# A change to a kernel

A Trainium2 kernel in raw Bass. Each change is traced through the code before it is run; then its result is given, and at the end why.

## The inputs

From the reference program:

~~~python
kernel_name = 'mk_rec_standalone_d1_rec_r8_ede5ce'
_drawn_inputs = setup_inputs
def setup_inputs(seed: int=0):
    np.random.seed(seed)
    _w = jnp.asarray
    def _rec_inputs():
        import jax
        import jax.numpy as jnp
        _rk = jax.random.key(seed)
        r_mask = jax.random.randint(jax.random.fold_in(_rk, 1), (512, 200), 0, 2, jnp.int32)
        return r_mask
    r_mask = _rec_inputs()
    def _L0_rec_setup():
        import jax, jax.numpy as jnp
        import numpy as np
        B, S, D = (512, 200, 64)
        POS_DIM = 2
        H1, H2 = (80, 40)
        NEG_INF = -1000000000.0
        key = jax.random.key(seed)
        ks = jax.random.split(key, 12)
        scale = lambda fan_in: 1.0 / np.sqrt(fan_in)
        return {'sequence_emb': jax.random.normal(ks[0], (B, S, D), dtype=jnp.float32), 'target_emb': jax.random.normal(ks[1], (B, D), dtype=jnp.float32), 'mask': jax.random.randint(ks[2], (B, S), 0, 2, dtype=jnp.int32), 'pos_emb': jax.random.normal(ks[3], (S, POS_DIM), dtype=jnp.float32) * 0.02, 'proj_w': jax.random.normal(ks[4], (D + POS_DIM, D), dtype=jnp.float32) * scale(D + POS_DIM), 'proj_b': jnp.zeros((D,), dtype=jnp.float32), 'w1': jax.random.normal(ks[5], (4 * D, H1), dtype=jnp.float32) * scale(4 * D), 'b1': jnp.zeros((H1,), dtype=jnp.float32), 'w2': jax.random.normal(ks[6], (H1, H2), dtype=jnp.float32) * scale(H1), 'b2': jnp.zeros((H2,), dtype=jnp.float32), 'w3': jax.random.normal(ks[7], (H2, 1), dtype=jnp.float32) * scale(H2), 'b3': jnp.zeros((1,), dtype=jnp.float32)}
    _L0_rec_all = _L0_rec_setup()
    _L0_rec_in = {k: v for k, v in _L0_rec_all.items() if k in ('sequence_emb', 'target_emb', 'pos_emb', 'proj_w', 'proj_b', 'w1', 'b1', 'w2', 'b2', 'w3', 'b3')}
    del _L0_rec_all
    return {'r_mask': r_mask, 'L0_rec_sequence_emb': _L0_rec_in['sequence_emb'], 'L0_rec_target_emb': _L0_rec_in['target_emb'], 'L0_rec_pos_emb': _L0_rec_in['pos_emb'], 'L0_rec_proj_w': _L0_rec_in['proj_w'], 'L0_rec_proj_b': _L0_rec_in['proj_b'], 'L0_rec_w1': _L0_rec_in['w1'], 'L0_rec_b1': _L0_rec_in['b1'], 'L0_rec_w2': _L0_rec_in['w2'], 'L0_rec_b2': _L0_rec_in['b2'], 'L0_rec_w3': _L0_rec_in['w3'], 'L0_rec_b3': _L0_rec_in['b3']}
def setup_inputs(seed=0):
    import zlib
    import numpy as np
    out = dict(_drawn_inputs(seed))
    spreads = {'L0_rec_proj_b': (0.0, 2.0), 'L0_rec_b1': (0.0, 2.0), 'L0_rec_b2': (0.0, 2.0)}
    factors = {'L0_rec_pos_emb': 64.0}
    for name, (base, spread) in spreads.items():
        noise = np.random.default_rng([zlib.crc32(name.encode()), seed]).standard_normal(out[name].shape)
        drawn = base * np.exp(spread * noise) if base else spread * noise
        out[name] = jnp.asarray(drawn.astype(out[name].dtype))
    for name, factor in factors.items():
        out[name] = (out[name] * factor).astype(out[name].dtype)
    return out
~~~

## The kernel

This version passes the check below. Lines that stand in the diff are not repeated here, as marked.

~~~python
import concourse.bass as bass
from concourse import mybir
from contextlib import ExitStack
def din_attention_program(nc, r_mask, seq, target, pos_emb, proj_w, proj_b, w1, b1, w2, b2, w3, b3, out):
    fp32 = mybir.dt.float32
    i32 = mybir.dt.int32
    ALU = mybir.AluOpType
    ACT = mybir.ActivationFunctionType
    AX = mybir.AxisListType
    B, S, D = seq.shape
    H1, H2 = w2.shape
    POS = pos_emb.shape[1]
    P = 128
    Q = B // P
    NP = S // 2
    NQ = S // 4
    NGRP = S // 8
    BLK = 16
    NBLK = -(-S // BLK)
    TILE = 32
    NT = P // TILE
    PPT = BLK // 2 // NT
# ... lines 23 to 33 stand in the diff
        return steps_of(c) // 2
    def last_pair(c):
        return (c * BLK + steps_of(c)) // 2 - 1
    def block_of_last_group(g):
        c = g * 8 // BLK
        return c if 0 <= g < NGRP and 4 * g + 3 == last_pair(c) else None
    L2_LAG, L3_LAG, ST_LAG = 1, 2, 3
    END = NGRP + ST_LAG
    seq_v = seq.rearrange("(q p) s d -> p q s d", p=P)
    seq_sq = seq.rearrange("(r k) (m i) (h d) -> i h r k m d", r=TILE, i=2, h=2)
    mask_v = r_mask.rearrange("(q p) s -> p q s", p=P)
    tgt_v = target.rearrange("(q p) d -> p q d", p=P)
    out_v = out.rearrange("(q p) d -> p q d", p=P)
    ctx = ExitStack()
    with ctx:
        ctx.enter_context(nc.allow_non_contiguous_dma(reason="squares of 32 features, small vectors, the position table"))
        def sb(name, shape, dt=fp32):
            return ctx.enter_context(nc.sbuf_tensor(name, shape, dt))
        def ps(name, n=512):
            return ctx.enter_context(nc.psum_tensor(name, [P, n], fp32))
        def sem(name):
            return ctx.enter_context(nc.semaphore(name))
        seq_sb = [sb(f"seq_sb{r}", [P, Q, BLK, D]) for r in range(RING)]
        squares = [sb(f"squares{r}", [P, SQ, 4, TILE]) for r in range(SQRING)]
        mask_i = sb("mask_i", [P, Q, S], i32)
        tgt_sb = sb("tgt_sb", [P, Q, D])
        pos_t = sb("pos_t", [POS, S])
        proj_t2 = sb("proj_t2", [D, 2, D])
        proj_p2 = sb("proj_p2", [POS, 2, D])
        proj_b2 = sb("proj_b2", [P, 1])
        w1_sb = sb("w1_sb", [P, 4, H1])
        w1a, w1b, w1c, w1d = (w1_sb[:, n, :] for n in range(4))
        b1_a = sb("b1_a", [1, 2, HALF])
        b1_b = sb("b1_b", [1, 8, HB])
        w2_raw = sb("w2_raw", [H1, H2])
        w2_two = sb("w2_two", [P, H2])
        b2_2 = sb("b2_2", [P, 1])
        w3_2 = sb("w3_2", [P, 1])
        b3_sb = sb("b3_sb", [P, 1])
        ident = sb("ident", [P, P])
        ones = sb("ones", [P, 1])
        first_act = sb("first_act", [P, 1])
        w_seq = sb("w_seq", [P, H1])
        wB = sb("wB", [P, 3, 2, HB])
        w_tgt2 = sb("w_tgt2", [P, P])
        tgt_t = sb("tgt_t", [D, 512])
        T2 = sb("T2", [P, 512])
        P_t = sb("P_t", [D, S])
        P_pair = sb("P_pair", [P, NP])
        UA = sb("UA", [P, 512])
        UB = sb("UB", [P, 512])
        b1_2 = sb("b1_2", [P, 2])
        VA = sb("VA", [P, S])
        VB = sb("VB", [P, NGRP])
        w2s = sb("w2s", [H1, 2, HALF])
        w2A = sb("w2A", [P, HALF])
        w2B = sb("w2B", [P, 2, HALF])
        repeat = sb("repeat", [H1, 8, HB])
        parity = sb("parity", [P, 2, 1])
        w3s = sb("w3s", [P, PPT, TILE])
        bias2 = sb("bias2", [P, 1])
        bias3 = sb("bias3", [P, 1])
        X1 = [sb(f"X1_{r}", [P, 4, 512]) for r in range(NX // 4)]
        X2 = [sb(f"X2_{r}", [P, 512]) for r in range(NX)]
        HidA = [sb(f"HidA{r}", [P, 2, 512]) for r in range(NZA)]
        HidB = [sb(f"HidB{r}", [P, 512]) for r in range(NZB)]
        G = [sb(f"G{r}", [P, 512]) for r in range(NG)]
# ... lines 101 to 109 stand in the diff
        pA = ps("pA", 1024)
        pL3, pST = pA[:, 0:512], pA[:, 512:1024]
        pB = ps("pB")
        pT = ps("pT")
        pL2 = [ps(f"pL2{i}") for i in range(4)]
        s_seq = [sem(f"seq_loaded{r}") for r in range(RING)]
# ... lines 116 to 122 stand in the diff
        s_mask = sem("mask_loaded")
        s_zero = sem("columns_cleared")
        s_set = sem("gpsimd_setup")
        s_pset = sem("tensor_setup")
        s_vset = sem("vector_setup")
        s_aset = sem("scalar_setup")
        s_x1 = sem("quad_transposed")
        s_x2 = sem("products_written")
        s_l1a = sem("layer1_first_units_done")
        s_l1b = sem("layer1_last_units_done")
        s_za = sem("targets_added_first_units")
        s_zb = sem("targets_added_last_units")
        s_ha = sem("hidden1_first_units_done")
        s_hb = sem("hidden1_last_units_done")
        s_l2 = sem("layer2_done")
        s_g = sem("hidden2_done")
        s_l3 = sem("layer3_done")
        s_rows = sem("rows_copied")
        s_st = sem("scores_transposed")
        s_fill = sem("scores_preset")
        s_soft = sem("softmax_step")
        s_exp = sem("exp_done")
        s_mix = sem("block_read")
        s_tree = sem("sum_step")
        s_sum = sem("block_summed")
        s_exp_v = sem("exp_for_vector_done")
        s_part = sem("vector_sum_step")
# ... lines 150 to 164 stand in the diff
            queue.dma_start(squares[g % SQRING][j * TILE:(j + 1) * TILE, :, :, :],
                            seq_sq[i, h, :, :, 4 * g:4 * g + 4, :]).then_inc(s_sq[g % SQRING], 16)
        @block.sync
# ... lines 168 to 179 stand in the diff
            for h in range(2):
                sp.dma_start(b2_2[h * HALF:h * HALF + H2, :], b2.rearrange("(h a) -> h a", a=1)).then_inc(s_late, 16)
                sp.dma_start(w3_2[h * HALF:h * HALF + H2, :], w3).then_inc(s_late, 16)
            sp.dma_start(b3_sb[:, :], b3.rearrange("(a b) -> a b", a=1).to_broadcast([P, 1])).then_inc(s_late, 16)
            for g in range(2, NGRP):
                if g >= SQRING:
                    sp.wait_ge(s_x1, 2 * (g - SQRING) + 2)
                for j in range(4):
# ... lines 188 to 200 stand in the diff
                  .then_inc(s_seq[c % RING], 16)
            sp.wait_ge(s_fin, 2)
            sp.dma_start(out_v, result[:, :, :]).then_inc(s_out, 16)
            sp.wait_ge(s_out, 16)
# ... lines 205 to 220 stand in the diff
            for h in range(2):
                act.dma_start(w2_two[h * HALF:(h + 1) * HALF, :], w2[0:HALF, :]).then_inc(s_w2, 16)
            def first_units(u):
                act.wait_ge(s_za, u + 1)
                for i in range(2):
                    h = HidA[u % NZA][:, i, :]
                    last = nc.scalar.activation(h, h, ACT.Tanh, scale=0.5, bias=VA[:, 4 * u + i:4 * u + i + 1])
                last.then_inc(s_ha, 1)
            def second_layer(p):
                act.wait_ge(s_l2, p // 4 + 1)
                if p >= NG:
                    act.wait_ge(s_l3, (p - NG) * 2 // BLK + 1)
                if p == 0:
                    act.wait_ge(s_vset, BIAS_SET)
                nc.scalar.activation(G[p % NG][:, :], pL2[p % 4][:, :], ACT.Tanh, scale=0.5, bias=bias2[:, 0:1])\
                  .then_inc(s_g, 1)
            for n in range(END):
                g = n - L2_LAG
                if 0 <= g < NGRP:
                    act.wait_ge(s_zb, g + 1)
                    nc.scalar.activation(HidB[g % NZB][:, :], HidB[g % NZB][:, :], ACT.Tanh, scale=0.5,
                                         bias=VB[:, g:g + 1]).then_inc(s_hb, 1)
                if n < NGRP:
                    first_units(2 * n)
                if 0 <= g < NGRP:
                    for j in range(4):
                        second_layer(4 * g + j)
                c = block_of_last_group(n - L3_LAG)
                if c is not None:
                    act.wait_ge(s_l3, c + 1)
                    if c > 0:
                        act.wait_ge(s_st, c)
                    nc.scalar.activation(rows[:, :].rearrange("p (r k) -> p r k", k=SQ), pL3.rearrange("p (k r) -> p r k", r=TILE), ACT.Identity, bias=bias3[:, 0:1]).then_inc(s_rows, 1)
                if n < NGRP:
                    first_units(2 * n + 1)
# ... lines 256 to 269 stand in the diff
            pe.wait_ge(s_set, 2)
# ... lines 271 to 297 stand in the diff
                  .then_inc(s_pset, 1)
            def setup_layer2():
                pe.wait_ge(s_vset, V_SET)
                pe.wait_ge(s_set, 3)
                pe.wait_ge(s_w2, 16 * N_W2)
                nc.tensor.matmul(pL2[2][:, 0:H2], repeat[HALF:H1, :, :].rearrange("k a m -> k (a m)"),
                                 w2_raw[HALF:H1, :], start=True, stop=True).then_inc(s_pset, 1)
                pe.wait_ge(s_vset, W3_SET)
                nc.tensor.matmul(pL2[1][:, 0:1], w2s[:, :, :].rearrange("k a m -> k (a m)"), ones[0:H1, :],
                                 start=True, stop=True)
                nc.tensor.matmul(pL2[1][:, 8:9], w3s[0:H2, 0, 0:1].to_broadcast([H2, P]), ones[0:H2, :],
                                 start=True, stop=True).then_inc(s_pset, 1)
            def x1(p):
                return X1[p // 4 % 2][:, p % 4, :]
            def x2(p):
                return X2[p % NX][:, :]
            def layer1_first(u):
                pe.wait_ge(s_x2, 2 * u + 2)
                if u >= 1:
                    pe.wait_ge(s_za, u)
                for w, x in ((w_seq[:, 0:HALF], x1), (w1_sb[:, 3, 0:HALF], x2)):
                    for k in range(2):
                        for i in range(2):
                            half = slice(i * D, (i + 1) * D)
                            last = nc.tensor.matmul(pA[k * HALF:(k + 1) * HALF, i * 512:(i + 1) * 512], w[half, :],
                                                    x(2 * u + k)[half, :], start=(x is x1), stop=(x is x2))
                last.then_inc(s_l1a, 1)
            def layer1_last(g):
                if g >= 1:
                    pe.wait_ge(s_zb, g)
                for n, x in ((0, x1), (1, x2)):
                    for j in range(4):
                        last = nc.tensor.matmul(pB[32 * j:32 * j + 32, :], wB_2d(n), x(4 * g + j),
                                                start=(n == 0), stop=(n == 1))
                last.then_inc(s_l1b, 1)
            def layer2_first(g):
                if g >= 1:
                    pe.wait_ge(s_g, 4 * g)
                else:
                    pe.wait_ge(s_vset, BIAS_SET)
                for k in range(2):
                    u = 2 * g + k
                    pe.wait_ge(s_ha, u + 1)
                    for i in range(2):
                        for r in range(2):
                            half = slice(r * HALF, (r + 1) * HALF)
                            nc.tensor.matmul(pL2[2 * k + r][i * HALF:(i + 1) * HALF, :], w2A[half, :],
                                             HidA[u % NZA][half, i, :], start=True, stop=False)
            def layer2_last(g):
                pe.wait_ge(s_hb, g + 1)
                for j in range(4):
                    quarter = slice(32 * j, 32 * j + 32)
                    last = nc.tensor.matmul(pL2[j][:, :], w2B[quarter, :, :].rearrange("k a m -> k (a m)"),
                                            HidB[g % NZB][quarter, :], start=False, stop=True)
                last.then_inc(s_l2, 1)
            def layer3(c, quads):
                pe.wait_ge(s_za, quads)
                if c > 0:
                    pe.wait_ge(s_rows, c)
                pe.wait_ge(s_g, last_pair(c) + 1)
                per = pairs_of(c) // NT
                for k in range(per):
                    for j in range(NT):
                        p = c * BLK // 2 + j * per + k
                        last = nc.tensor.matmul(pL3[j * TILE:(j + 1) * TILE, :], w3s[:, k, :], G[p % NG][:, :],
                                                start=(k == 0), stop=(k == per - 1))
                last.then_inc(s_l3, 1)
            def transpose_scores(c, quads):
                pe.wait_ge(s_za, quads)
                if c > 0:
                    pe.wait_ge(s_soft, SOFT * c)
                pe.wait_ge(s_rows, c + 1)
# ... lines 370 to 378 stand in the diff
                    if c is not None:
                        pe.wait_ge(s_rows, c + 1)
                    c = block_of_last_group(n - 1 - ST_LAG)
# ... lines 382 to 387 stand in the diff
                if n < NGRP:
                    layer1_first(2 * n + 1)
                if n == 0:
                    setup_layer2()
                if 0 <= g < NGRP:
                    layer2_last(g)
                c = block_of_last_group(n - ST_LAG)
                if c is not None:
                    transpose_scores(c, min(2 * n + 2, NQ))
                c = block_of_last_group(n - L3_LAG)
                if c is not None:
                    layer3(c, min(2 * n + 2, NQ))
                if n < NGRP:
                    layer1_last(n)
        @block.gpsimd
        def _(pool):
            nc.gpsimd.memset(ones[:, :], 1.0)
            nc.gpsimd.memset(ident[:, :], 0.0).then_inc(s_set, 1)
            pool.wait_ge(s_set, 1)
            nc.gpsimd.affine_select(out=ident[:, :], in_=ident[:, :], compare_op=ALU.not_equal, fill=1.0, base=0,
                                    pattern=[[-1, P]], channel_multiplier=1).then_inc(s_set, 1)
            pool.wait_ge(s_set, 2)
            nc.gpsimd.tensor_copy(repeat[HALF:H1, :, :], ident[HALF:H1, HALF:H1].unsqueeze(1).to_broadcast([HB, 8, HB]))\
              .then_inc(s_set, 1)
            pool.wait_ge(s_set, 3)
            for r in range(2):
                nc.gpsimd.memset(masked[r][:, :, 1:BLK + 1], NEG_INF).then_inc(s_fill, 1)
            nc.gpsimd.memset(acc[:, :, :], 0.0).then_inc(s_tree, 1)
# ... lines 416 to 422 stand in the diff
                    pool.wait_ge(s_tree, steps)
                else:
# ... lines 425 to 431 stand in the diff
                nc.gpsimd.tensor_copy(mix[:, 0:k, 0:n, D], e[:, 0:k, 1:n + 1]).then_inc(s_tree, 1)
                nc.gpsimd.tensor_tensor(acc[:, 0:k, :], acc[:, 0:k, :], e[:, 0:k, 0:1].to_broadcast([P, k, D + 1]),
                                        ALU.mult).then_inc(s_tree, 1)
                steps += 2
                pool.wait_ge(s_mix, c + 1)
                while n > 1:
                    n //= 2
                    pool.wait_ge(s_tree, steps)
                    nc.gpsimd.tensor_tensor(mix[:, 0:k, 0:n, :], mix[:, 0:k, 0:n, :], mix[:, 0:k, n:2 * n, :], ALU.add)\
                      .then_inc(s_tree, 1)
                    steps += 1
                pool.wait_ge(s_tree, steps)
                nc.gpsimd.tensor_tensor(acc[:, 0:k, :], acc[:, 0:k, :], mix[:, 0:k, 0, :], ALU.add).then_inc(s_sum, 1)
        @block.vector
        def _(dve):
            nc.vector.memset(b2_2[:, :], 0.0)
            nc.vector.memset(w3_2[:, :], 0.0).then_inc(s_zero, 1)
            nc.vector.memset(wB[:, :, :, :], 0.0).then_inc(s_zero, 1)
            nc.vector.memset(w2s[:, :, :], 0.0)
            nc.vector.memset(w2A[:, :], 0.0)
            nc.vector.memset(w2B[:, :, :], 0.0)
            nc.vector.memset(w3s[:, :, :], 0.0)
            nc.vector.memset(masked[0][:, :, 0:1], LOWEST)
            def transpose_quad(u):
                g, k = divmod(u, 2)
                dve.wait_ge(s_sq[g % SQRING], 64 * (g // SQRING + 1))
                if g >= 2:
                    dve.wait_ge(s_l1b, g - 1)
                nc.vector.transpose(X1[g % 2][:, 2 * k:2 * k + 2, :],
                                    squares[g % SQRING][:, :, 2 * k:2 * k + 2, :].rearrange("p k m d -> p m k d"))\
                  .then_inc(s_x1, 1)
            def products(u):
                dve.wait_ge(s_x1, u + 1)
                for p in (2 * u, 2 * u + 1):
                    if p >= NX:
                        dve.wait_ge(s_l1b, (p - NX) // 4 + 1)
                    nc.vector.scalar_tensor_tensor(out=X2[p % NX][:, :], in0=pT[:, :], scalar=P_pair[:, p:p + 1],
                                                   in1=X1[p // 4 % 2][:, p % 4, :], op0=ALU.add, op1=ALU.mult)\
                      .then_inc(s_x2, 1)
# ... lines 471 to 483 stand in the diff
                nc.vector.tensor_tensor(w_tgt2[half, :].rearrange("p (n h) -> p n h", n=n),
                                        w1_sb[half, 0, h0:h1].unsqueeze(1).to_broadcast([D, n, h1 - h0]),
                                        w1_sb[half, 2, h0:h1].unsqueeze(1).to_broadcast([D, n, h1 - h0]), ALU.add)
            nc.vector.tensor_tensor(w_seq[:, :], w1b, w1c, ALU.subtract)
            dve.wait_ge(s_zero, 2)
            for h in range(2):
                half = slice(h * D, (h + 1) * D)
                nc.vector.tensor_tensor(wB[half, 0, h, :], w1_sb[half, 1, HALF:H1], w1_sb[half, 2, HALF:H1],
                                        ALU.subtract)
                nc.vector.tensor_copy(wB[half, 1, h, :], w1_sb[half, 3, HALF:H1])
# ... lines 494 to 529 stand in the diff
                                        ALU.add).then_inc(s_zero, 1)
                dve.wait_ge(s_zero, 3)
                dve.wait_ge(s_pset, W2_MM)
                for i in range(2):
                    nc.vector.tensor_scalar(w2B[:, i, 0:H2], pL2[2][:, 0:H2], parity[:, i, :], 0.5, ALU.mult, ALU.mult)
                dve.wait_ge(s_pset, SUM_MM)
                nc.vector.tensor_scalar(bias2[:, :], pL2[1][:, 0:1], b2_2[:, 0:1], 0.5, ALU.add, ALU.mult)
# ... lines 537 to 561 stand in the diff
                x = n // NT
                scores = pST.rearrange("p (q j x) -> p q j x", q=Q, j=NT)[:, :, :, 0:x]
                dve.wait_ge(s_st, c + 1)
                dve.wait_ge(s_fill, c + 1)
                if c == 0:
                    dve.wait_ge(s_mask, 16)
                nc.vector.copy_predicated(
                    masked[c % 2][:, :, 1:n + 1].rearrange("p q (j x) -> p q j x", j=NT),
                    mask_i[:, :, c * BLK:c * BLK + n].rearrange("p q (j x) -> p q j x", j=NT),
                    scores).then_inc(s_soft, 1)
                dve.wait_ge(s_soft, SOFT * c + 1)
                nc.vector.tensor_reduce(new_max, masked[c % 2][:, :, 0:n + 1], AX.X, ALU.max).then_inc(s_soft, 1)
                dve.wait_ge(s_soft, SOFT * c + 2)
                if c >= 2:
                    dve.wait_ge(s_exp, c - 1)
                nc.vector.tensor_tensor(shifted[c % 2][:, :, 0:n + 1], masked[c % 2][:, :, 0:n + 1],
                                        new_max.to_broadcast([P, Q, n + 1]), ALU.subtract).then_inc(s_soft, 1)
                nc.vector.tensor_copy(masked[(c + 1) % 2][:, :, 0:1], new_max).then_inc(s_soft, 1)
            def targets_first(u):
                dve.wait_ge(s_l1a, u + 1)
                if u >= NZA:
                    dve.wait_ge(s_l2, (u - NZA) // 2 + 1)
                nc.vector.tensor_tensor(HidA[u % NZA][:, :, :], pA[:, :].rearrange("p (i b) -> p i b", i=2),
                                        UA[:, :].unsqueeze(1).to_broadcast([P, 2, 512]), ALU.add).then_inc(s_za, 1)
            def targets_last(g):
                dve.wait_ge(s_l1b, g + 1)
# ... lines 588 to 594 stand in the diff
                if n + 1 < NGRP:
# ... lines 596 to 601 stand in the diff
                if n < NGRP:
                    targets_first(2 * n + 1)
                if n == 0:
# ... lines 605 to 617 stand in the diff
            nc.vector.tensor_tensor(result[:, :, :], acc[:, :, 0:D], inv[:, :, :].to_broadcast([P, Q, D]), ALU.mult)\
              .then_inc(s_fin, 1)
_INS = ['r_mask', 'L0_rec_sequence_emb', 'L0_rec_target_emb', 'L0_rec_pos_emb', 'L0_rec_proj_w', 'L0_rec_proj_b',
        'L0_rec_w1', 'L0_rec_b1', 'L0_rec_w2', 'L0_rec_b2', 'L0_rec_w3', 'L0_rec_b3']
def kernel(**inputs):
    import numpy as _np
    import concourse.bacc as _bacc
    from concourse import mybir as _mybir
    from concourse.bass_utils import run_bass_kernel_spmd as _run
    nc = _bacc.Bacc("TRN2", target_bir_lowering=False, num_devices=1)
    arrays, args = {}, []
    for name in _INS:
        a = _np.ascontiguousarray(inputs[name])
        arrays[f"in_{name}"] = a
        args.append(nc.dram_tensor(f"in_{name}", a.shape, _mybir.dt.from_np(a.dtype), kind="ExternalInput").ap())
    b, _, d = inputs['L0_rec_sequence_emb'].shape
    out = nc.dram_tensor("out_dram", (b, d), _mybir.dt.float32, kind="ExternalOutput").ap()
    din_attention_program(nc, *args, out)
    r = _run(nc, [arrays], core_ids=[0])
    return r.results[0]["out_dram"]
~~~

## The check

Each version is built for the chip and then run in the instruction-level simulator with its race detector on. The run must end, and the outputs must be finite and agree with the reference within bounds. A version can fail by a data race, a semaphore race, a deadlock, NaN or inf, wrong values, a read of memory that it has not written, or a refusal by the build. The simulator fills memory that was never written with NaN and refuses most reads of bytes that still belong to an earlier tile.

## Change 1, to the kernel above

~~~diff
--- before.py
+++ after.py
@@ -23,11 +23,12 @@
     SQ = B // TILE
     HALF = 64
     HB = H1 - HALF
-    SHARED = NBLK - 2
-    QP = Q // 2
+    SHARED = NBLK - 3
+    KEPT = {SHARED: 2, SHARED + 1: 1, SHARED + 2: 1}
+    MOST = Q - min(KEPT.values())
     NEG_INF = -1000000000.0
     LOWEST = -3.0e38
-    NX, NZA, NZB, NG, RING, SQRING = 8, 4, 2, 12, 2, 4
+    NX, NZA, NZB, NG, NE, RING, SQRING = 8, 4, 2, 12, 3, 2, 4
     def steps_of(c):
         return min(BLK, S - c * BLK)
     def pairs_of(c):
@@ -101,9 +102,9 @@
         rows = sb("rows", [P, 512])
         masked = [sb(f"masked{r}", [P, Q, BLK + 1]) for r in range(2)]
         shifted = [sb(f"shifted{r}", [P, Q, BLK + 1]) for r in range(2)]
-        E = [sb(f"E{r}", [P, Q, BLK + 1]) for r in range(2)]
+        E = [sb(f"E{r}", [P, Q, BLK + 1]) for r in range(NE)]
         mix = sb("mix", [P, Q, BLK, D + 1])
-        mix_v = sb("mix_v", [P, Q - QP, BLK, D])
+        mix_v = sb("mix_v", [P, MOST * D * BLK])
         acc = sb("acc", [P, Q, D + 1])
         inv = sb("inv", [P, Q, 1])
         result = sb("result", [P, Q, D])
@@ -116,7 +117,9 @@
         s_sq = [sem(f"squares_loaded{r}") for r in range(SQRING)]
         s_tgt = sem("target_loaded")
         s_proj = sem("projection_loaded")
+        s_pos = sem("positions_loaded")
         s_w1 = sem("w1_loaded")
+        s_pb = sem("projection_bias_loaded")
         s_small = sem("first_biases_loaded")
         s_w2 = sem("w2_loaded")
         s_late = sem("w3_and_biases_loaded")
@@ -150,15 +153,16 @@
         s_fin = sem("final_step")
         s_out = sem("output_stored")
         SOFT = 4
-        TGT_T, P_SET, W_SET, B1_SET, V_SET, W2_SET, W3_SET, U_SET, BIAS_SET = range(1, 10)
-        TGT_TR, P_MM, T_MM, B1_MM, V_MM, U_MM, W2_MM, SUM_MM = range(1, 9)
-        N_PROJ, N_W1, N_SMALL, N_W2, N_LATE = 3, 2, 4, 3, 5
-        shared_bank = {SHARED: pB, SHARED + 1: pT}
+        TGT_T, W_SET, P_SET, U_SET, B1_SET, V_SET, W2_SET, W3_SET, BIAS_SET = range(1, 10)
+        TGT_TR, T_MM, P_MM, U_MM, V_MM, B1_MM, W2_MM, SUM_MM = range(1, 9)
+        N_W1, N_SMALL, N_W2, N_LATE = 2, 2, 3, 5
+        shared_bank = {SHARED: pT, SHARED + 1: pB, SHARED + 2: pL2[0]}
         def exp_v(c):
-            w = steps_of(c) + 1
-            return shared_bank[c][:, 0:(Q - QP) * w].rearrange("p (q x) -> p q x", q=Q - QP)
+            w, k = steps_of(c) + 1, Q - KEPT[c]
+            return shared_bank[c][:, 0:k * w].rearrange("p (q x) -> p q x", q=k)
         def part_v(c):
-            return shared_bank[c][:, 256:256 + (Q - QP) * (D + 1)].rearrange("p (q d) -> p q d", q=Q - QP)
+            k = Q - KEPT[c]
+            return shared_bank[c][:, 256:256 + k * (D + 1)].rearrange("p (q d) -> p q d", q=k)
         block = ctx.enter_context(nc.Block())
         def load_squares(queue, g, j):
             i, h = divmod(j, 2)
@@ -168,12 +172,12 @@
         def _(sp):
             sp.dma_start(tgt_sb[:, :, :], tgt_v).then_inc(s_tgt, 16)
             sp.dma_start(proj_t2[:, :, :], proj_w[0:D, :].unsqueeze(1).to_broadcast([D, 2, D])).then_inc(s_proj, 16)
+            sp.dma_start(w1_sb[0:D, :, :], w1.rearrange("(n d) h -> d n h", d=D)).then_inc(s_w1, 16)
             for j in range(2):
                 load_squares(sp, 0, j)
-            sp.dma_start(w1_sb[0:D, :, :], w1.rearrange("(n d) h -> d n h", d=D)).then_inc(s_w1, 16)
             for h in range(2):
                 sp.dma_start(proj_b2[h * D:(h + 1) * D, :], proj_b.rearrange("(d a) -> d a", a=1))\
-                  .then_inc(s_small, 16)
+                  .then_inc(s_pb, 16)
             for j in range(4):
                 load_squares(sp, 1, j)
             sp.wait_ge(s_zero, 1)
@@ -188,13 +192,13 @@
                     load_squares(sp, g, j)
                 if g == 2:
                     sp.dma_start(mask_i[:, :, :], mask_v).then_inc(s_mask, 16)
-                if g % 2 == 1:
-                    c = (g - 3) // 2
+                if g % 2 == 1 and g >= 5:
+                    c = (g - 5) // 2
                     if c >= RING:
                         sp.wait_ge(s_mix, c - RING + 1)
                     sp.dma_start(seq_sb[c % RING][:, :, :, :], seq_v[:, :, c * BLK:(c + 1) * BLK, :])\
                       .then_inc(s_seq[c % RING], 16)
-            for c in range((NGRP - 4) // 2 + 1, NBLK):
+            for c in range((NGRP - 2 - 5) // 2 + 1, NBLK):
                 sp.wait_ge(s_mix, c - RING + 1)
                 n = steps_of(c)
                 sp.dma_start(seq_sb[c % RING][:, :, 0:n, :], seq_v[:, :, c * BLK:c * BLK + n, :])\
@@ -205,16 +209,16 @@
         @block.scalar
         def _(act):
             act.dma_start(proj_p2[:, :, :], proj_w[D:D + POS, :].unsqueeze(1).to_broadcast([POS, 2, D]))\
-               .then_inc(s_proj, 16)
-            act.dma_start(pos_t[:, :], pos_emb.rearrange("s j -> j s")).then_inc(s_proj, 16)
+               .then_inc(s_pos, 16)
+            act.dma_start(pos_t[:, :], pos_emb.rearrange("s j -> j s")).then_inc(s_pos, 16)
+            act.dma_start(w1_sb[D:2 * D, :, :], w1.rearrange("(n d) h -> d n h", d=D)).then_inc(s_w1, 16)
+            act.wait_ge(s_set, 1)
+            nc.scalar.activation(first_act[:, :], ones[:, :], ACT.Tanh)
             for j in range(2, 4):
                 load_squares(act, 0, j)
-            act.dma_start(w1_sb[D:2 * D, :, :], w1.rearrange("(n d) h -> d n h", d=D)).then_inc(s_w1, 16)
             b1_row = b1.rearrange("(a h) -> a h", a=1)
             act.dma_start(b1_a[:, :, :], b1_row[:, 0:HALF].unsqueeze(1).to_broadcast([1, 2, HALF])).then_inc(s_small, 16)
             act.dma_start(b1_b[:, :, :], b1_row[:, HALF:H1].unsqueeze(1).to_broadcast([1, 8, HB])).then_inc(s_small, 16)
-            act.wait_ge(s_set, 1)
-            nc.scalar.activation(first_act[:, :], ones[:, :], ACT.Tanh)
             act.wait_ge(s_pset, T_MM)
             nc.scalar.activation(T2[:, :], pT[:, :], ACT.Copy).then_inc(s_aset, 1)
             act.dma_start(w2_raw[:, :], w2).then_inc(s_w2, 16)
@@ -256,14 +260,15 @@
                 c = block_of_last_group(n - ST_LAG)
                 if c is not None:
                     act.wait_ge(s_soft, SOFT * c + 3)
-                    if c >= 2:
-                        act.wait_ge(s_sum, c - 1)
                     w = steps_of(c) + 1
-                    if c >= SHARED:
-                        nc.scalar.activation(exp_v(c), shifted[c % 2][:, QP:Q, 0:w], ACT.Exp).then_inc(s_exp_v, 1)
-                        nc.scalar.activation(E[c % 2][:, 0:QP, 0:w], shifted[c % 2][:, 0:QP, 0:w], ACT.Exp).then_inc(s_exp, 1)
-                    else:
-                        nc.scalar.activation(E[c % 2][:, :, 0:w], shifted[c % 2][:, :, 0:w], ACT.Exp).then_inc(s_exp, 1)
+                    k = KEPT.get(c, Q)
+                    if k < Q:
+                        if c == SHARED + 1:
+                            act.wait_ge(s_zb, NGRP)
+                        nc.scalar.activation(exp_v(c), shifted[c % 2][:, k:Q, 0:w], ACT.Exp).then_inc(s_exp_v, 1)
+                    if c >= NE:
+                        act.wait_ge(s_sum, c - NE + 1)
+                    nc.scalar.activation(E[c % NE][:, 0:k, 0:w], shifted[c % 2][:, 0:k, 0:w], ACT.Exp).then_inc(s_exp, 1)
         @block.tensor
         def _(pe):
             pe.wait_ge(s_tgt, 16)
@@ -271,27 +276,30 @@
             for q in range(Q):
                 last = nc.tensor.transpose(pA[0:D, q * P:(q + 1) * P], tgt_sb[:, q, :], ident[:, :])
             last.then_inc(s_pset, 1)
-            pe.wait_ge(s_proj, 16 * N_PROJ)
-            nc.tensor.matmul(pL2[0][:, 0:S], proj_p2[:, :, :].rearrange("k a m -> k (a m)"), pos_t[:, :],
-                             start=True, stop=True).then_inc(s_pset, 1)
             pe.wait_ge(s_vset, TGT_T)
+            pe.wait_ge(s_proj, 16)
             nc.tensor.matmul(pT[:, :], proj_t2[:, :, :].rearrange("k a m -> k (a m)"), tgt_t[:, :],
                              start=True, stop=True).then_inc(s_pset, 1)
-            pe.wait_ge(s_small, 16 * N_SMALL)
-            nc.tensor.matmul(pL2[3][:, 0:1], b1_a[:, :, :].rearrange("k a m -> k (a m)"), ones[0:1, :],
-                             start=True, stop=True)
-            nc.tensor.matmul(pL2[3][:, 1:2], b1_b[:, :, :].rearrange("k a m -> k (a m)"), ones[0:1, :],
+            pe.wait_ge(s_pos, 16 * 2)
+            nc.tensor.matmul(pL2[3][:, 0:S], proj_p2[:, :, :].rearrange("k a m -> k (a m)"), pos_t[:, :],
                              start=True, stop=True).then_inc(s_pset, 1)
+            def setup_layer1_bias():
+                pe.wait_ge(s_small, 16 * N_SMALL)
+                nc.tensor.matmul(pL2[2][:, 64:65], b1_a[:, :, :].rearrange("k a m -> k (a m)"), ones[0:1, :],
+                                 start=True, stop=True)
+                nc.tensor.matmul(pL2[2][:, 65:66], b1_b[:, :, :].rearrange("k a m -> k (a m)"), ones[0:1, :],
+                                 start=True, stop=True).then_inc(s_pset, 1)
             def wB_2d(n):
                 return wB[:, n, :, :].rearrange("k a m -> k (a m)")
             def setup_biases():
-                pe.wait_ge(s_vset, W_SET)
+                pe.wait_ge(s_vset, P_SET)
                 nc.tensor.matmul(pL2[1][:, 0:S], w_tgt2[0:D, :], P_t[:, :], start=True, stop=True)
                 for j in range(4):
                     last = nc.tensor.matmul(pL2[2][32 * j:32 * j + 32, 0:NGRP], wB_2d(2), P_pair[:, j:NP:4],
                                             start=True, stop=True)
                 last.then_inc(s_pset, 1)
             def setup_targets():
+                pe.wait_ge(s_vset, W_SET)
                 pe.wait_ge(s_aset, 1)
                 nc.tensor.matmul(pL2[0][:, :], w_tgt2[0:D, :], T2[0:D, :], start=True, stop=True)
                 nc.tensor.matmul(pB[:, :], w_tgt2[D:2 * D, :], T2[D:2 * D, :], start=True, stop=True)\
@@ -370,9 +378,9 @@
                 for q in range(Q):
                     last = nc.tensor.transpose(pST[:, q * P:(q + 1) * P], rows[:, q * P:(q + 1) * P], ident[:, :])
                 last.then_inc(s_st, 1)
+            setup_targets()
             setup_biases()
-            setup_targets()
-            pe.wait_ge(s_vset, U_SET)
+            setup_layer1_bias()
             for n in range(END):
                 if n < NGRP:
                     c = block_of_last_group(n - 1 - L3_LAG)
@@ -382,6 +390,8 @@
                     if c is not None:
                         pe.wait_ge(s_soft, SOFT * (c + 1))
                     layer1_first(2 * n)
+                if n == 0:
+                    pe.wait_ge(s_vset, U_SET)
                 g = n - L2_LAG
                 if 0 <= g < NGRP:
                     layer2_first(g)
@@ -416,7 +426,7 @@
             steps = 1
             for c in range(NBLK):
                 n = steps_of(c)
-                e = E[c % 2]
+                e = E[c % NE]
                 pool.wait_ge(s_exp, c + 1)
                 pool.wait_ge(s_seq[c % RING], 16 * (c // RING + 1))
                 if c == 0:
@@ -425,7 +435,7 @@
                     pool.wait_ge(s_sum, c)
                 if c + 2 < NBLK:
                     nc.gpsimd.memset(masked[c % 2][:, :, 1:BLK + 1], NEG_INF).then_inc(s_fill, 1)
-                k = QP if c >= SHARED else Q
+                k = KEPT.get(c, Q)
                 nc.gpsimd.tensor_tensor(mix[:, 0:k, 0:n, 0:D], seq_sb[c % RING][:, 0:k, 0:n, :],
                                         e[:, 0:k, 1:n + 1].unsqueeze(3).to_broadcast([P, k, n, D]), ALU.mult)\
                   .then_inc(s_mix, 1)
@@ -471,13 +481,6 @@
             dve.wait_ge(s_pset, TGT_TR)
             nc.vector.tensor_copy(tgt_t[:, :].rearrange("d (k r) -> d k r", r=TILE),
                                   pA[0:D, 0:512].rearrange("d (r k) -> d k r", k=SQ)).then_inc(s_vset, 1)
-            dve.wait_ge(s_pset, P_MM)
-            dve.wait_ge(s_small, 16 * N_SMALL)
-            nc.vector.tensor_scalar(P_t[:, :], pL2[0][0:D, 0:S], proj_b2[0:D, 0:1], None, ALU.add)
-            for h in range(2):
-                half = slice(h * D, (h + 1) * D)
-                last = nc.vector.tensor_scalar(P_pair[half, :], pL2[0][half, h:S:2], proj_b2[half, 0:1], None, ALU.add)
-            last.then_inc(s_vset, 1)
             dve.wait_ge(s_w1, 16 * N_W1)
             for h, n, h0, h1 in ((0, 2, 0, HALF), (1, 8, HALF, H1)):
                 half = slice(h * D, (h + 1) * D)
@@ -494,36 +497,43 @@
                 last = nc.vector.tensor_tensor(wB[half, 2, h, :], w1_sb[half, 0, HALF:H1], w1_sb[half, 2, HALF:H1],
                                                ALU.add)
             last.then_inc(s_vset, 1)
+            dve.wait_ge(s_pset, P_MM)
+            dve.wait_ge(s_pb, 16 * 2)
+            nc.vector.tensor_scalar(P_t[:, :], pL2[3][0:D, 0:S], proj_b2[0:D, 0:1], None, ALU.add)
+            for h in range(2):
+                half = slice(h * D, (h + 1) * D)
+                last = nc.vector.tensor_scalar(P_pair[half, :], pL2[3][half, h:S:2], proj_b2[half, 0:1], None, ALU.add)
+            last.then_inc(s_vset, 1)
             transpose_quad(0)
-            dve.wait_ge(s_vset, W_SET)
+            dve.wait_ge(s_vset, P_SET)
             dve.wait_ge(s_aset, 1)
             products(0)
+            dve.wait_ge(s_pset, U_MM)
+            nc.vector.tensor_copy(UA[:, :], pL2[0][:, :])
+            nc.vector.tensor_copy(UB[:, :], pB[:, :]).then_inc(s_vset, 1)
             dve.wait_ge(s_pset, B1_MM)
-            nc.vector.tensor_copy(b1_2[:, :], pL2[3][:, 0:2]).then_inc(s_vset, 1)
+            nc.vector.tensor_copy(b1_2[:, :], pL2[2][:, 64:66]).then_inc(s_vset, 1)
             dve.wait_ge(s_vset, B1_SET)
-            dve.wait_ge(s_pset, V_MM)
             for h in range(2):
                 half = slice(h * HALF, (h + 1) * HALF)
                 nc.vector.tensor_scalar(VA[half, 0:S - 2 * h], pL2[1][half, 2 * h:S], b1_2[half, 0:1], 0.5,
                                         ALU.add, ALU.mult)
             nc.vector.tensor_scalar(VB[:, :], pL2[2][:, 0:NGRP], b1_2[:, 1:2], 0.5, ALU.add, ALU.mult).then_inc(s_vset, 1)
-            dve.wait_ge(s_w2, 16 * N_W2)
-            nc.vector.tensor_scalar(w2A[:, 0:H2], w2_two[:, :], 0.5, None, ALU.mult)
-            for i in range(2):
-                last = nc.vector.tensor_scalar(w2s[:, i, 0:H2], w2_raw[:, :], 0.5, None, ALU.mult)
-            last.then_inc(s_vset, 1)
-            dve.wait_ge(s_late, 16 * N_LATE)
-            flat = w3s[:, :, :].rearrange("p k c -> p (k c)")
-            for i in range(2):
-                half = slice(i * HALF, i * HALF + H2)
-                last = nc.vector.tensor_scalar(flat[half, i::TILE + 2],
-                                               w3_2[half, :].to_broadcast([H2, PPT]), 0.5, None, ALU.mult)
-            last.then_inc(s_vset, 1)
-            dve.wait_ge(s_pset, U_MM)
-            nc.vector.tensor_copy(UA[:, :], pL2[0][:, :])
-            nc.vector.tensor_copy(UB[:, :], pB[:, :]).then_inc(s_vset, 1)
             transpose_quad(1)
             products(1)
+            def layer2_inputs():
+                dve.wait_ge(s_w2, 16 * N_W2)
+                nc.vector.tensor_scalar(w2A[:, 0:H2], w2_two[:, :], 0.5, None, ALU.mult)
+                for i in range(2):
+                    last = nc.vector.tensor_scalar(w2s[:, i, 0:H2], w2_raw[:, :], 0.5, None, ALU.mult)
+                last.then_inc(s_vset, 1)
+                dve.wait_ge(s_late, 16 * N_LATE)
+                flat = w3s[:, :, :].rearrange("p k c -> p (k c)")
+                for i in range(2):
+                    half = slice(i * HALF, i * HALF + H2)
+                    last = nc.vector.tensor_scalar(flat[half, i::TILE + 2],
+                                                   w3_2[half, :].to_broadcast([H2, PPT]), 0.5, None, ALU.mult)
+                last.then_inc(s_vset, 1)
             def layer2_weights():
                 dve.wait_ge(s_set, 2)
                 nc.vector.tensor_reduce(parity[:, :, :], ident[:, :].rearrange("p (j i h) -> p i j h", j=4, i=2), AX.XY,
@@ -537,25 +547,26 @@
                 nc.vector.tensor_tensor(bias3[:, :], pL2[1][:, 8:9], b3_sb[:, :], ALU.add).then_inc(s_vset, 1)
             PART = 5
             def share_sum(c):
-                n = steps_of(c)
+                n, q0 = steps_of(c), KEPT[c]
+                k = Q - q0
                 done = PART * (c - SHARED)
                 e, part = exp_v(c), part_v(c)
+                prod = mix_v[:, 0:k * D * n].rearrange("p (q d s) -> p q d s", q=k, d=D)
                 dve.wait_ge(s_exp_v, c - SHARED + 1)
-                dve.wait_ge(s_sum, SHARED)
                 dve.wait_ge(s_seq[c % RING], 16 * (c // RING + 1))
+                dve.wait_ge(s_sum, SHARED if c == SHARED or KEPT[c - 1] == q0 and c > SHARED + 1 else c)
                 if done:
                     dve.wait_ge(s_part, done)
-                nc.vector.tensor_tensor(mix_v[:, :, 0:n, :], seq_sb[c % RING][:, QP:Q, 0:n, :],
-                                        e[:, :, 1:n + 1].unsqueeze(3).to_broadcast([P, Q - QP, n, D]), ALU.mult)\
+                nc.vector.tensor_tensor(prod.rearrange("p q d s -> p q s d"), seq_sb[c % RING][:, q0:Q, 0:n, :],
+                                        e[:, :, 1:n + 1].unsqueeze(3).to_broadcast([P, k, n, D]), ALU.mult)\
                   .then_inc(s_part, 1)
-                nc.vector.tensor_tensor(acc[:, QP:Q, :], acc[:, QP:Q, :],
-                                        e[:, :, 0:1].to_broadcast([P, Q - QP, D + 1]), ALU.mult).then_inc(s_part, 1)
+                nc.vector.tensor_tensor(acc[:, q0:Q, :], acc[:, q0:Q, :], e[:, :, 0:1].to_broadcast([P, k, D + 1]),
+                                        ALU.mult).then_inc(s_part, 1)
                 nc.vector.tensor_reduce(part[:, :, D:D + 1], e[:, :, 1:n + 1], AX.X, ALU.add).then_inc(s_part, 1)
                 dve.wait_ge(s_part, done + 1)
-                nc.vector.tensor_reduce(part[:, :, 0:D], mix_v[:, :, 0:n, :].rearrange("p q s d -> p q d s"), AX.X, ALU.add)\
-                  .then_inc(s_part, 1)
+                nc.vector.tensor_reduce(part[:, :, 0:D], prod, AX.X, ALU.add).then_inc(s_part, 1)
                 dve.wait_ge(s_part, done + 4)
-                nc.vector.tensor_tensor(acc[:, QP:Q, :], acc[:, QP:Q, :], part, ALU.add).then_inc(s_part, 1)
+                nc.vector.tensor_tensor(acc[:, q0:Q, :], acc[:, q0:Q, :], part, ALU.add).then_inc(s_part, 1)
             new_max = pST.rearrange("p (q x) -> p q x", q=Q)[:, :, TILE - 1:TILE]
             def softmax_step(c):
                 n = steps_of(c)
@@ -588,7 +599,7 @@
                 if g >= NZB:
                     dve.wait_ge(s_l2, g - NZB + 1)
                 nc.vector.tensor_tensor(HidB[g % NZB][:, :], pB[:, :], UB[:, :], ALU.add).then_inc(s_zb, 1)
-            dve.wait_ge(s_vset, U_SET)
+            dve.wait_ge(s_vset, V_SET)
             for n in range(END):
                 if 0 <= n - 1 < NGRP:
                     targets_last(n - 1)
@@ -596,6 +607,8 @@
                     transpose_quad(2 * n + 2)
                 if n < NGRP:
                     targets_first(2 * n)
+                if n == 0:
+                    layer2_inputs()
                 if n + 1 < NGRP:
                     products(2 * n + 2)
                     transpose_quad(2 * n + 3)
@@ -605,13 +618,14 @@
                     layer2_weights()
                 c = block_of_last_group(n - ST_LAG)
                 if c is not None:
-                    if c > SHARED:
-                        share_sum(c - 1)
                     softmax_step(c)
                 if n + 1 < NGRP:
                     products(2 * n + 3)
-            share_sum(NBLK - 1)
-            dve.wait_ge(s_part, 2 * PART)
+                if n == NGRP:
+                    share_sum(SHARED)
+            share_sum(SHARED + 1)
+            share_sum(SHARED + 2)
+            dve.wait_ge(s_part, 3 * PART)
             dve.wait_ge(s_sum, NBLK)
             nc.vector.reciprocal(inv[:, :, :], acc[:, :, D:D + 1]).then_inc(s_fin, 1)
             dve.wait_ge(s_fin, 1)
~~~

### Trace

1. The hunks in order.
   - Constants: `SHARED = NBLK - 3`, `KEPT`, `MOST`, `NE = 3`. With S=200, BLK=16: NBLK=13, SHARED=10, KEPT={10:2, 11:1, 12:1}, MOST=3, NGRP=25, Q=4, END=28.
   - Buffers: `E` has 3 slots; `mix_v` is flat, 3*64*16 = 3072 floats (before 2*16*64 = 2048).
   - Semaphores: `s_pos` and `s_pb` are new; set and MM indices are renumbered; `shared_bank` is pT, pB, pL2[0].
   - sync queue: w1 earlier, proj_b on s_pb, seq loads from g=5.
   - scalar: position loads on s_pos, first_act earlier; the exp part has new waits.
   - tensor: setup reordered, P matmul to pL2[3], b1 to pL2[2] columns 64:66; the U_SET wait moves into the loop.
   - gpsimd: E[c % NE], KEPT.
   - vector: setup reordered, layer2_inputs moved into the loop, share_sum rewritten and moved.

2. Space. E grows by 4*17*4 = 272 bytes and mix_v by 4096 bytes per partition. Most of the total: seq_sb 2*16384=32768; squares 4*(16*4*32*4=8192)=32768; mask_i 3200; tgt_sb 1024; pos_t 800; proj_t2 and proj_p2 1024; w1_sb 1280; X1 2*8192=16384; X2 8*2048=16384; HidA 4*4096=16384; HidB 4096; G 12*2048=24576; tgt_t, T2, UA, UB 8192; P_t, P_pair 1200; VA, VB 900; ident 512; w2 and w3 tables, wB, w_tgt2, repeat about 3500; rows 2048; masked and shifted 1088; E 816; mix 4*16*65*4=16640; mix_v 12288; acc and result 2064. The sum is near 200,000 bytes against about 208 KiB = 212,992. The margin exceeds 5 KiB.

3. TensorE setup order. Increments of s_pset: TGT_TR=1, T_MM=2, P_MM=3, then setup_targets U_MM=4, setup_biases V_MM=5, setup_layer1_bias B1_MM=6, setup_layer2 W2_MM=7, SUM_MM=8. They match `range(1, 9)`. All come from one queue in order.

4. VectorE s_vset order: tgt_t 1, wB 2 (W_SET), P_pair 3 (P_SET), UA/UB 4 (U_SET), b1_2 5, VB 6 (V_SET), layer2_inputs 7 (W2_SET) and 8 (W3_SET), bias3 9. They match. W2_SET before W3_SET as named.

5. Deadlock in setup? setup_targets waits W_SET (vector: needs s_w1 and s_zero>=2) and s_aset 1 (scalar after T_MM). setup_biases waits P_SET: vector needs P_MM 3, done before. Vector then runs transpose_quad(0), products(0), waits U_MM 4, then B1_MM 6; tensor reaches 6 after s_small 32? N_SMALL is now 2, with b1_a and b1_b each 16 on s_small: 32. s_pb receives two, waited as 32; s_pos two, waited as 32; s_proj one, waited as 16. No counts mismatch.

6. First-loop deadlock. Tensor n=0: layer1_first(0) waits s_x2 2 from products(0); then U_SET, already passed by the vector. pA is free: tgt transposes were read by vector before TGT_T, which tensor waited on. layer1_first(1) waits s_x2>=4, products(1) before the vector's loop, and s_za>=1. Vector n=0: transpose_quad(2), targets_first(0), layer2_inputs (w2, late DMAs), products(2), transpose_quad(3), targets_first(1), layer2_weights, products(3). setup_layer2 waits V_SET, s_set 3, s_w2, then W3_SET 8, given by layer2_inputs before. products(2) needs s_x1 only; p=4,5 < NX=8. transpose_quad(3) needs squares group 1, issued early. N_LATE loads sit on sync after s_zero 1. No cycle appears: targets_first(1) needs s_l1a 2, which needs only s_za 1 from the vector's loop.
   w2 loads on scalar: `act.dma_start(w2_raw...)` follows the T2 copy, which needs T_MM alone. It resolves.

7. PSUM banks in setup. pL2[3]: P matmul written, vector reads P_t and P_pair. Next tensor write to pL2[3] is layer2_first(0), behind BIAS_SET. pL2[2]: VB region 0:25 written by setup_biases, columns 64:66 by setup_layer1_bias, both before B1_MM. The vector reads pL2[2] only after B1_MM 6. Does anything write pL2[2] during that read? setup_layer2 writes pL2[2][:, 0:40] after V_SET 6, which is signalled by the VB write that reads it last. The VA reads of pL2[1] precede VB on the same in-order engine, and completion at VB covers them. Start flags: `start=True` clears bits only, data kept, so V values survive the b1 matmuls, and the b1 start clears bits of finished groups. pL2[0]: U matmul; read before U_SET; next write layer2_first(0) after BIAS_SET. pB: U matmul; read at U_SET; layer1_last(0) writes after the tensor wait on U_SET, which the new line `if n == 0: pe.wait_ge(s_vset, U_SET)` gives before it. pT: T matmul, read by scalar and by products.
   Scalar reads pT (T2 copy) while products(0) reads pT: vector waits s_aset 1 first. Closed.
   pL2[1]: setup_biases writes; the vector reads before V_SET; setup_layer2 writes after W3_SET. Closed.

8. Same-engine reads after writes on vector. wB and w_tgt2 are read by tensor after W_SET. UA is read by targets_first(0) and UB by targets_last(0), both after `dve.wait_ge(s_vset, V_SET)` >= U_SET. b1_2 read after B1_SET wait. VA on scalar: first_units waits s_za 1, after V_SET. HidB's bias VB is likewise behind s_zb. P_pair is waited on with P_SET before products(0). w_seq is read by tensor at layer1_first after s_x2, incremented later than W_SET. layer2_first uses w2A behind BIAS_SET. w2s memset and later layer2_inputs writes: the vector zeroing in program order, write after write on one engine; the same spacing as before, with many waits between.

9. The first activation. `first_act` waits s_set 1: the memset of ident increments it, ones memset precedes it on the Pool queue. Each core serves its own partitions and completion of the later instruction on all cores follows the earlier one per core, so ones is written. That wait is unchanged. Scalar then issues squares loads; no cycle with gpsimd.

10. Sequence loads. Loop g in 2..24: odd g≥5 gives c=(g-5)//2: g=5→0, 7→1, 9→2 … 23→9. The tail starts at (25-2-5)//2+1 = 10, to 12. All 13 blocks appear once. For c≥2 the wait is s_mix ≥ c-1: at g=9, c=2 waits s_mix 1, so gpsimd must have block 0's product. That needs s_exp 1, which occurs at n-ST_LAG for group 1 (c=0): n=4. To reach n=4, vector's transposes reach quads 2n+2=10, group 5, already issued since squares 8 precede. At g=23, c=9 waits s_mix 8, block 7's exp: last group 15, n=18, transposes reach group 19, issued. Group 24 follows. No cycle.
    Overwriting seq_sb[c%2] needs every reader of block c-2 finished. For c=12 the tail waits s_mix ≥ 11, block 10 by gpsimd. But vector's share_sum(10) also reads seq_sb[0][:, 2:4] for block 10, and the DMA for c=12 overwrites seq_sb[0][:, :, 0:8, :]. Does s_mix order it? s_mix is incremented by gpsimd's product `.then_inc(s_mix, 1)`, count c+1 after block c, covering only q 0:2. In the passing code SHARED was 11, blocks 11 and 12 were shared and no later load touched their slots. Now block 10 is shared and block 12 reuses slot 0. Is there any other wait in the printed tail? `for c in range((NGRP - 2 - 5) // 2 + 1, NBLK): sp.wait_ge(s_mix, c - RING + 1)`, then `n = steps_of(c)` and `sp.dma_start(...)`: nothing on s_part.

11. Could another path order them? Gpsimd's s_mix reaches 11 after s_exp 11 (scalar's E exp for block 10), seq 10, and s_sum 10. Scalar writes exp_v(10) first, then E; vector's product for block 10 waits s_exp_v 1, s_seq and s_sum 10. It sits at `if n == NGRP: share_sum(SHARED)`, n=25. Block 10's last group is 21, so softmax_step(10) runs at n=24 and exp(10) follows on scalar at n=24. Meanwhile vector still has products, targets_last(24) and the rest of n=25 ahead of share_sum(10). Gpsimd waits for nothing from share_sum(10). So s_mix 11 can fire with the vector's multiply still reading q 2:4. The DMA's semaphore wait has no clock of vector's s_part reads. Nothing orders the read of seq_sb[0][:, 2:4, 0:8] with the load write.

12. The vector's wait for seq slot 0 in share_sum(10): `16 * (10//2 + 1)` = 96, while block 12's load takes it to 112; ≥96 remains true either way, so it does not catch it. A late vector read would give block 12 rows in block 10's sum.

13. Remaining places. exp_v(10) in pT: product readers of pT finish by products(49); vector softmax_step(10) at n=24 follows products(48) and (49) at n=23, and s_soft gives the order. exp_v(11) in pB waits s_zb 25, the last pB read. exp_v(12) in pL2[0]: softmax 12 occurs at n=27, after second_layer read pL2[0], and s_soft gives the order. acc ordering: share_sum(10) waits s_sum 10, touching q 2:4 while gpsimd touches 0:2. share_sum(11) waits s_sum 11, since KEPT differs and q 1 was gpsimd's; share_sum(12) waits s_sum 10 again, c=12 > SHARED+1 and KEPT equal, with s_part ordering itself. Gpsimd block 11 uses q 0 alone. Operand legality: one PSUM input per multiply, and the reduce runs from SBUF. E slots: s_sum ≥ c-2 frees E[c%3].

14. Weighing. Counts, banks and setup order all hold. The fault met is the block 12 load into seq_sb[0], released by gpsimd's s_mix alone while vector reads block 10's q 2:4 from it. No wait on any schedule orders the two, so the race detector should flag it. The forecast is a data race.

Verdict before the run: it fails with a data race (chance of passing: 6 in 100).

### Result

The version failed with a data race.

~~~text
RaceCondition: Single-core race (core 0)
WRITE(seq_sb0) without proper synchronization with prior op READ(seq_sb0) which is DVE instruction #307, but this WRITE is only synchronized with DVE instructions through #304. The current op is SDMA packets on HWDGE queue of SP (qSPDynamicHW) engines 0,1,2,3,4,5,6,7,8,9,10,11,12,13,14,15 (#121 on engine 0).
Prior Instruction I-3207 : DVE TensorTensor wait:S[block_summed]>=10 out=[dt.float32@mix_v_set:[[3072, 128], [1024, 2], [1, 16], [16, 64]]] in=[dt.float32@seq_sb0_set+2048:[[4096, 128], [1, 2048]], dt.float32@pT_set+1:[[512, 128], [17, 2], [1, 16], [0, 64]]] op=AluOpType.mult  update:S[vector_sum_step]++1
Current Instruction I-206 :  SP DMACopy wait:S[block_read]>=11 out=[dt.float32@seq_sb0_set:[[4096, 128], [1024, 4], [1, 512]]] in=[dt.float32@in_L0_rec_sequence_emb_set+12288:[[12800, 128], [1638400, 4], [1, 512]]] queue=qSPDynamicHW mode=Copy oob_is_err=True cce_op=AluOpType.bypass single_packet=False ant_dge_precooked=True  update:S[seq_loaded0]+=16
~~~

## Trying a fix

Steps 10 and 11 found this. I-3207 is share_sum(10)'s multiply, reading seq_sb0 from byte 2048, that is q 2:4. I-206 is block 12's load, waiting only for block_read>=11. DVE is covered through #304, not #307. The load also needs vector_sum_step's first increment.

~~~diff
--- before.py
+++ after.py
@@ -154,4 +154,5 @@
         s_out = sem("output_stored")
         SOFT = 4
+        PART = 5
         TGT_T, W_SET, P_SET, U_SET, B1_SET, V_SET, W2_SET, W3_SET, BIAS_SET = range(1, 10)
         TGT_TR, T_MM, P_MM, U_MM, V_MM, B1_MM, W2_MM, SUM_MM = range(1, 9)
@@ -201,4 +202,6 @@
             for c in range((NGRP - 2 - 5) // 2 + 1, NBLK):
                 sp.wait_ge(s_mix, c - RING + 1)
+                if c - RING >= SHARED:
+                    sp.wait_ge(s_part, PART * (c - RING - SHARED) + 1)
                 n = steps_of(c)
                 sp.dma_start(seq_sb[c % RING][:, :, 0:n, :], seq_v[:, :, c * BLK:c * BLK + n, :])\
@@ -546,5 +549,4 @@
                 nc.vector.tensor_scalar(bias2[:, :], pL2[1][:, 0:1], b2_2[:, 0:1], 0.5, ALU.add, ALU.mult)
                 nc.vector.tensor_tensor(bias3[:, :], pL2[1][:, 8:9], b3_sb[:, :], ALU.add).then_inc(s_vset, 1)
-            PART = 5
             def share_sum(c):
                 n, q0 = steps_of(c), KEPT[c]
~~~

Only c = 12 takes the new wait, for s_part >= 1, which share_sum(10)'s multiply posts after its read. That multiply needs block 10's load, exp_v(10) and s_sum 10, none of which depends on block 12's load, so no cycle arises. Blocks 11 and 12 are not overwritten. PART merely moves to the shared scope, and no buffer grows. The remaining risk is a second fault in the reordered setup or the PSUM banks, hidden so far by this late race. Chance of passing: 88 in 100.

The patched version passed the check.

The pass confirms that ordering block 12's load after VectorE's shared read removes the race; the patched version was not run on a chip. The patch cures the fault and keeps the three-block split. It gives up only the chance for that load to overtake the read. One detail of the try is false: "from byte 2048". The offset counts floats, 2 × 16 × 64, so the read starts at byte 8192 of each partition.

## Why change 1 failed

A slot may be refilled only after every reader has finished, and a wait on one engine's counter says nothing of another's read unless the counted increment is itself ordered after that read. The rule comes from the code and the message. Before the change `SHARED = NBLK - 2` made blocks 11 and 12 the shared ones, and no later load reused their slots. On a chip (not run) the DMA could overwrite rows before VectorE reads them, since the engines synchronise only through semaphores.

The trace in hindsight. Steps 10 to 12 decided it, and the run of the patched version bears them out.

Step 13's "share_sum(12) waits s_sum 10 again" holds: `KEPT[11]` equals `KEPT[12]` and 12 > 11, so the expression gives `SHARED`, 10. Step 1's 3072 floats for `mix_v` and step 10's 13 blocks recount. Step 8's "BIAS_SET" for w2A holds.

Four details do not hold as written, and none changes the verdict. Step 11's "vector still has products" is wrong: the last one, products(49), runs at n=23, so after softmax_step(10) only targets_last(24) stands ahead of share_sum(10). Step 13's "the reduce runs from SBUF" holds for the reduce of `prod` only; the one into `part[:, :, D:D + 1]` reads `e`, which is in PSUM. Step 6's "already passed by the vector" is too strong: VectorE increments `s_vset` to U_SET after products(0), though it waits there only on matmuls that TensorE has already issued, so no cycle follows.

Step 8's "the same spacing as before" is wrong: `layer2_inputs` now runs inside the loop after `targets_first(0)`, so more instructions than before stand between the memsets of `w2s` and `w2A` and the writes over them. The patched version shows no second failure in the setup reorder.

To carry over. When a change lets a second engine read a ring buffer, or moves such sharing to an earlier block, list every later load into that slot and check that it is ordered after the new reader's last read as well as the old one's, by a wait on that reader's increment or by a chain of waits that includes it.
